# A change to a kernel

A Trainium2 kernel in raw Bass. Each change is traced through the code before it is run; then its result is given, and at the end why.

## The inputs

From the reference program:

~~~python
kernel_name = 'mk_gps_d4_gnn_r32_4ba3d9'
~~~

The reference program's inputs, by name, type and shape:

~~~text
x: float32 [3125, 256]
src: int32 [50000]
dst: int32 [50000]
edge_attr_128: float32 [50000, 128]
edge_type_2: int32 [50000]
L0_gnn_W1: float32 [256, 256]
L0_gnn_att_src1: float32 [4, 64]
L0_gnn_att_dst1: float32 [4, 64]
L0_gnn_b1: float32 [256]
L0_gnn_W2: float32 [256, 256]
L0_gnn_att_src2: float32 [4, 64]
L0_gnn_att_dst2: float32 [4, 64]
L0_gnn_b2: float32 [256]
L0_mix_Wq: float32 [256, 256]
L0_mix_bq: float32 [256]
L0_mix_Wk: float32 [256, 256]
L0_mix_bk: float32 [256]
L0_mix_Wv: float32 [256, 256]
L0_mix_bv: float32 [256]
L0_mix_Wfc: float32 [256, 256]
L0_mix_bfc: float32 [256]
L0_ffn_gate_w: float32 [256, 8]
L0_ffn_gate_b: float32 [8]
L0_ffn_W1: float32 [8, 256, 512]
L0_ffn_b1: float32 [8, 512]
L0_ffn_W2: float32 [8, 512, 256]
L0_ffn_b2: float32 [8, 256]
L1_gnn_W1: float32 [256, 256]
L1_gnn_W2: float32 [256, 256]
L1_mix_w_qkv: float32 [256, 768]
L1_mix_b_qkv: float32 [768]
L1_mix_kln_g: float32 [32]
L1_mix_kln_b: float32 [32]
L1_mix_vln_g: float32 [32]
L1_mix_vln_b: float32 [32]
L1_mix_w1: float32 [256, 256]
L1_mix_b1: float32 [256]
L1_mix_w2: float32 [256, 256]
L1_mix_b2: float32 [256]
L1_ffn_gate_w: float32 [256, 8]
L1_ffn_gate_b: float32 [8]
L1_ffn_w1: float32 [8, 256, 1024]
L1_ffn_b1: float32 [8, 1024]
L1_ffn_w2: float32 [8, 1024, 256]
L1_ffn_b2: float32 [8, 256]
L2_gnn_Wn: float32 [256, 256]
L2_gnn_bn: float32 [256]
L2_gnn_We: float32 [256, 128]
L2_gnn_be: float32 [256]
L2_gnn_attn: float32 [1, 1, 256]
L2_mix_W_qkv: float32 [256, 384]
L2_mix_W_out: float32 [128, 256]
L2_mix_b_out: float32 [256]
L2_ffn_gate_w: float32 [256, 16]
L2_ffn_gate_b: float32 [16]
L2_ffn_w1: float32 [16, 256, 512]
L2_ffn_b1: float32 [16, 512]
L2_ffn_w2: float32 [16, 512, 256]
L2_ffn_b2: float32 [16, 256]
L2_ffn_gamma: float32 [256]
L2_ffn_beta: float32 [256]
L3_gnn_Wk: float32 [2, 256, 256]
L3_gnn_Wq: float32 [2, 256, 256]
L3_gnn_Wv: float32 [2, 256, 256]
L3_gnn_Wa: float32 [2, 256, 256]
L3_gnn_Watt: float32 [2, 32, 2, 8, 8]
L3_gnn_Wmsg: float32 [2, 32, 2, 8, 8]
L3_gnn_pri: float32 [2, 32, 2]
L3_gnn_skip: float32 [2]
L3_mix_w_qkv: float32 [1536, 256]
L3_mix_w_out: float32 [256, 512]
L3_mix_b_out: float32 [256]
L3_ffn_router_w: float32 [8, 256]
L3_ffn_w1: float32 [8, 256, 256]
L3_ffn_b1: float32 [8, 256]
L3_ffn_w2: float32 [8, 256, 256]
L3_ffn_b2: float32 [8, 256]
~~~

## The kernel

This version passes the check below. Parts that the changes do not touch are left out, as marked.

~~~python
from contextlib import ExitStack
import concourse.bass as bass
from concourse import mybir
F32 = mybir.dt.float32
BF16 = mybir.dt.bfloat16
I32 = mybir.dt.int32
U32 = mybir.dt.uint32
ALU = mybir.AluOpType
ACT = mybir.ActivationFunctionType
AX = mybir.AxisListType
N, D, E = 3125, 256, 50000
P = 125
NT = N // P
ER = E // P
EG = 4
TE = 416
assert E // 128 + NT <= TE and TE % EG == 0
NG = TE // EG
# ... lines 19 to 29 left out
def later(i, n=2):
    return not isinstance(i, int) or i >= n
def piped(eng, count, stages, unroll=4):
# ... lines 33 to 39 left out
    last = count // unroll * unroll
# ... lines 41 to 47 left out
        self.nc, self.ins, self.out = nc, ins, out
# ... lines 49 to 53 left out
        self.core, self.nc, self.name = core, core.nc, name
# ... lines 55 to 66 left out
    def sb(self, name, shape, dt=F32):
        return self.ctx.enter_context(self.nc.sbuf_tensor(f"{self.name}_{name}", shape, dt))
    def psum(self, name, shape, dt=F32):
        return self.ctx.enter_context(self.nc.psum_tensor(f"{self.name}_{name}", shape, dt))
    def sem(self, name):
        self.sems.append(self.nc.alloc_semaphore(f"{self.name}_{name}"))
        return self.sems[-1]
    def block(self):
        return self.ctx.enter_context(self.nc.Block())
def constants(core, keep):
    core.ident = keep.sb("ident", [128, 128])
    core.ones = keep.sb("ones", [128, 128])
    core.tri = keep.sb("tri", [128, 128])
    core.low = keep.sb("low", [128, 128])
    core.iota = keep.sb("iota", [128, 128])
    core.iotap = keep.sb("iotap", [128, 1])
    core.minusp = keep.sb("minusp", [128, 1])
    with Phase(core, "const") as ph:
        made = ph.sem("made")
        block = ph.block()
# ... lines 87 to 99 left out
def sort_edges(core, keep):
    ins = core.ins
    core.e_src = keep.sb("e_src", [128, TE], I32)
    core.e_srct = keep.sb("e_srct", [128, TE], I32)
    core.e_row = keep.sb("e_row", [128, TE])
    core.e_loc = keep.sb("e_loc", [128, TE])
    core.e_first = keep.sb("e_first", [128, TE])
    core.t_dst = keep.sb("t_dst", [104, 4])
    core.t_open = keep.sb("t_open", [104, 4])
    core.e_ee = keep.sb("e_ee", [128, TE])
    core.e_blk = keep.sb("e_blk", [1, TE], I32)
    core.locrow = core.dram("locrow", (TE * 128,))
    core.locrow16 = core.dram("locrow16", (TE * 128,), BF16)
    core.resets = core.dram("resets", (2, TE, 128))
    core.chain = core.dram("chain", (3, 2 * TE))
# ... lines 115 to 119 left out
    G = 8
# ... lines 121 to 162 left out
            def _(gp):
                gp.memset(pad[:, :, :], 0)
                gp.drain()
                gp.memset(pad[:, :, 1:2], -1).then_inc(padded, 1)
# ... lines 167 to 180 left out
            def _(act):
                for i in range(2):
                    act.wait_ge(turned, i + 1)
                    act.copy(rowsb[:, i, :, :], pt[:, :, :]).then_inc(rows_out, 1)
# ... lines 185 to 210 left out
            total = ph.sb("total", [P, NT])
# ... lines 212 to 221 left out
            counted = ph.sem("counted")
            block = ph.block()
            @block.gpsimd
            def _(gp):
                gp.iota(io[:, :], [[1, TE]], 0, 0, allow_small_or_imprecise_dtypes=True).then_inc(counted, 1)
# ... lines 227 to 394 left out
    with Phase(core, "cols") as ph:
        R, J = 104, 4
# ... lines 397 to 401 left out
        row = ph.sb("row", [R, J, 128])
# ... lines 403 to 412 left out
        pt = ph.psum("pt", [R, J, 128])
        pc = ph.psum("pc", [128, 3, 512])
        loaded, cols, turned, rows, stored, windows = (ph.sem("loaded"), ph.sem("cols"), ph.sem("turned"), ph.sem("rows"),
                                                       ph.sem("stored"), ph.sem("windows"))
        made, back, flagged, flags_in, chained = (ph.sem("made"), ph.sem("back"), ph.sem("flagged"), ph.sem("flags_in"), ph.sem("chained"))
        block = ph.block()
# ... lines 419 to 519 left out
def blocks_of(core, engine, first, n):
    _, blks = core.nc.values_load_multi_w_load_instructions(
        core.e_blk[0:1, bass.ds(first, n)], engines=[engine], min_val=0, max_val=NT - 1,
        skip_runtime_bounds_check_because="sort_edges counts the blocks up, from 0 to at most NT - 1")
    return blks
def edge_pass(core, name, kind, H, CT, acc, refs, crow, table, idx, look=None):
    nc = core.nc
    NCH, R, HT = TE // CT, CT * H, CT // 2
    W = table.shape[1]
    F = D if kind == "hgt" else 0
    X = F + D
    WO = D + H + (H if kind == "gat" else 0)
    QT = 1 if kind == "ee" else CT // 4
    LT = BF16 if kind == "gat" else F32
    with Phase(core, name) as ph:
        ix = ph.sb("ix", [128, 8, CT], I32)
        g = ph.sb("g", [128, 4, CT, max(F + WO, W)])
        here = ph.sb("here", [128, 2, CT, P + 1])
# ... lines 538 to 544 left out
        rows = ph.psum("rows", [R, 512])
# ... lines 546 to 552 left out
            parts = ph.sb("parts", [P, NT, H, 3], BF16)
# ... lines 554 to 556 left out
        s_ix, s_parts = ph.sem("ix"), ph.sem("parts")
        s_g = [ph.sem(f"g{b}") for b in range(4)]
        s_loc = [ph.sem(f"loc{b}") for b in range(2)]
        s_mask = [ph.sem(f"mask{b}") for b in range(2)]
        s_kept = [ph.sem(f"kept{b}") for b in range(4)]
        s_hot, s_found, s_prod, s_raw, s_rows, s_top, s_back, s_x, s_ex, s_msg, s_here, s_out, s_staged, s_added = (
            ph.sem(n) for n in ("hot", "found", "prod", "raw", "rows", "top", "back", "x", "ex", "msg", "here", "out", "staged", "added"))
        block = ph.block()
# ... lines 565 to 568 left out
            def indices(k, b):
                gp.tensor_copy(ix[:, b, :], idx[:, bass.ds(k * CT, CT)]).then_inc(s_ix, 1)
            def gather(k, b):
                if later(k, 4):
                    gp.wait_ge(s_out, CT * (k - 3))
                gp.wait_ge(s_ix, k + 1)
                gp.nop(nofuse=True)
                for j in range(CT):
                    gp.indirect_dma_start(g[:, b % 4, j, 0:W], None, table,
                                          bass.IndirectOffsetOnAxis(ap=ix[:, b, j:j + 1].bitcast(U32), axis=0)).then_inc(s_g[b % 4], 16)
# ... lines 579 to 679 left out
        def _(v):
# ... lines 681 to 725 left out
            def edges_here(q):
                def body(k, b):
                    if q == 0 and later(k):
                        v.wait_ge(s_out, CT * (k - 1))
                    v.tensor_tensor(here[:, b % 2, 4 * q:4 * q + 4, :], core.iota[:, 0:P + 1].unsqueeze(1).to_broadcast([128, 4, P + 1]),
                                    core.e_row[:, bass.ds(k * CT + 4 * q, 4)].unsqueeze(2).to_broadcast([128, 4, P + 1]), ALU.is_equal
                                    ).then_inc(s_here, 1)
                return body
# ... lines 734 to 769 left out
            blks = [None] * CT
            def add(t):
                def body(k, b):
# ... lines 773 to 777 left out
                    slot = acc[:, bass.ds(blks[t], 1), 0:WO].rearrange("p o c -> p (o c)")
# ... lines 779 to 789 left out
def edge_join(core, name, H, CT, acc, refs, crow, tops):
    NCH, R, J = TE // CT, CT * H, 4
    WA = D + 2 * H
    WC = WA + (H + 1 if tops else 0)
    with Phase(core, name) as ph:
# ... lines 795 to 809 left out
        block = ph.block()
        @block.sync
        def _(sp):
            for i in range(3):
                sp.dma_start(rule[:, i, :], core.chain[i, :].partition_broadcast(H)).then_inc(loaded, 16)
            for j in range(J):
                sp.dma_start(part[:, j, 0:D + H], crow[104 * j:104 * j + 104, :]).then_inc(parts_in, 16)
# ... lines 817 to 835 left out
        def _(act):
            act.wait_ge(scaled, 1)
            act.activation(fac[:, 1:], fwd[:, :], ACT.Exp).then_inc(fac_ready, 1)
        @block.vector
        def _(v):
# ... lines 841 to 858 left out
            v.sem_inc(scaled, 1)
# ... lines 860 to 871 left out
            def one_hot(t):
                if t >= 2:
                    v.wait_ge(out_s, t - 1)
                v.tensor_tensor(hot[:, t % 2, :, :], core.iota[0:104, 0:P].unsqueeze(1).to_broadcast([104, J, P]),
                                at[:, t, :].unsqueeze(2).to_broadcast([104, J, P]), ALU.is_equal).then_inc(hot_s, 1)
            def put(t):
                v.wait_ge(out_s, t + 1)
                o = p_out[:, t % 2, :]
                a = acc[:, t, 0:D].rearrange("p (h c) -> p h c", h=H)
                v.scalar_tensor_tensor(out=a, in0=o[:, D + H:WA].unsqueeze(2).to_broadcast([P, H, D // H]), scalar=1.0, in1=a, op0=ALU.add, op1=ALU.mult)
                v.scalar_tensor_tensor(out=acc[:, t, D:D + H], in0=o[:, D + H:WA], scalar=1.0, in1=acc[:, t, D:D + H], op0=ALU.add, op1=ALU.mult)
                if tops:
                    v.tensor_scalar(keep[:, t % 2:t % 2 + 1], o[:, WA + H:WC], -1.0, 1.0, ALU.mult, ALU.add)
                v.drain()
                if tops:
                    v.scalar_tensor_tensor(out=acc[:, t, D + H:WA], in0=acc[:, t, D + H:WA], scalar=keep[:, t % 2:t % 2 + 1], in1=o[:, WA:WA + H],
                                           op0=ALU.mult, op1=ALU.add)
                v.tensor_tensor(acc[:, t, 0:D + H], acc[:, t, 0:D + H], o[:, 0:D + H], ALU.add)
                v.drain()
                v.sem_inc(joined, 1)
            one_hot(0)
            for t in range(NT):
# ... lines 894 to 955 stand in the diff
        block = ph.block()
        @block.sync
        def _(sp):
            with core.nc.allow_non_contiguous_dma(reason="short rows"):
                for dst, src in pairs:
                    sp.dma_start(dst, src).then_inc(moved, 16)
            sp.wait_ge(moved, 16 * len(pairs))
def on_vector(core, name, body):
    with Phase(core, name) as ph:
        block = ph.block()
        @block.vector
        def _(v):
            body(v)
            v.drain()
def on_scalar(core, name, body):
    with Phase(core, name) as ph:
        block = ph.block()
        @block.scalar
        def _(act):
            body(act)
            act.drain()
# ... lines 977 to 980 left out
def normalize(core, name, src, dst, G=1, gain=None):
    C = src.shape[2]
    W = C // G
    with Phase(core, name) as ph:
        st = ph.sb("st", [P, NT * G, 6])
        mv = ph.sb("mv", [P, NT * G, 2])
        ve = ph.sb("ve", [P, NT * G])
        sd = ph.sb("sd", [P, NT * G])
        rs = ph.sb("rs", [P, NT * G])
        TQ = 5 if C <= 512 else 1
        sq = ph.sb("sq", [P, 2, TQ, C])
# ... lines 992 to 995 left out
        block = ph.block()
        @block.vector
        def _(v):
# ... lines 999 to 1006 left out
            else:
# ... lines 1008 to 1014 left out
                for i in range(NT // TQ):
                    v.wait_ge(squared, i + 1)
                    v.tensor_reduce(ve[:, i * TQ * G:(i + 1) * TQ * G], sq[:, i % 2, :, :].rearrange("p t (g c) -> p (t g) c", g=G),
                                    AX.X, ALU.add).then_inc(taken, 1)
# ... lines 1019 to 1023 left out
            v.sem_inc(var, 1)
# ... lines 1025 to 1035 left out
        def _(act):
            for i in range(NT // TQ if G > 1 else 0):
                act.wait_ge(less, i + 1)
                if i >= 2:
                    act.wait_ge(taken, i - 1)
                act.activation(sq[:, i % 2, :, :], dst[:, i * TQ:(i + 1) * TQ, :], ACT.Square).then_inc(squared, 1)
            act.wait_ge(var, 1)
            act.activation(sd[:, :], ve[:, :], ACT.Sqrt).then_inc(root, 1)
def project(core, name, src, w, M, use, bias=None, table=None):
    mode, dst = use
    cuts = [(c, min(c + 512, M)) for c in range(0, M, 512)]
    with Phase(core, name) as ph:
        rows = ph.sb("rows", [P, 4, D])
        xt = ph.sb("xt", [128, 4, 2, P])
        pt = ph.psum("pt", [128, 2, 512])
# ... lines 1051 to 1054 left out
        s_rows, s_turn, s_xt, s_mm, s_used = ph.sem("rows"), ph.sem("turned"), ph.sem("xt"), ph.sem("mm"), ph.sem("used")
        ptv = pt[:, :, 0:2 * P].rearrange("c b (k p) -> c b k p", k=2)
        block = ph.block()
        @block.tensor
        def _(pe):
            def turn(t, b):
# ... lines 1061 to 1076 left out
        def _(act):
            def lay(t, b):
                act.wait_ge(s_turn, t + 1)
                if later(t, 4):
                    act.wait_ge(s_mm, t - 3)
                act.copy(xt[:, b, :, :], ptv[:, b % 2, :, :]).then_inc(s_xt, 1)
            each(act, NT, lay, 4, peel=True)
# ... lines 1084 to 1126 left out
def weights(core, ph, name, M, *srcs):
    w = ph.sb(name, [128, 2, M])
    pairs, c = [], 0
    for src in srcs:
        m = src.shape[1]
        pairs.append((w[:, :, c:c + m], src.rearrange("(k p) m -> p k m", p=128)))
        c += m
    move(core, f"{ph.name}_{name}_in", pairs)
    return w
def rowvec(core, ph, name, M, *srcs, parts=1):
    r = ph.sb(name, [parts, M])
    pairs, c = [], 0
    for src in srcs:
        m = src.shape[0]
        pairs.append((r[:, c:c + m], src.partition_broadcast(parts)))
        c += m
    move(core, f"{ph.name}_{name}_in", pairs)
    return r
# ... lines 1145 to 1172 left out
def gat(core, name, src, g, W, att_src, att_dst, b):
    H, CT = 4, 8
    ins = core.ins
    th, crow = core.dram(f"{name}_th", (N, D + H)), core.dram(f"{name}_crow", (TE, D + H))
    with Phase(core, name) as ph:
        acc = ph.sb("acc", [P, NT, D + 2 * H])
# ... lines 1179 to 1190 left out
        s_self, has, ref, f = (t[:, i, :, :] for i in range(4))
# ... lines 1192 to 1229 left out
def gram(core, name, kv, K, left, right, out, sums=None):
    C = K // 128
    W = kv.shape[2]
    with Phase(core, name) as ph:
        st = ph.sb("st", [P, 4, W])
        acc = ph.psum("acc", [128, 512])
        ones = ph.psum("ones", [128, 512])
        s_st, s_mm, s_all = ph.sem("st"), ph.sem("mm"), ph.sem("all")
        block = ph.block()
# ... lines 1239 to 1269 left out
        block = ph.block()
        @block.gpsimd
        def _(gp):
            gp.memset(a[:, :], scale).then_inc(s, 1)
            gp.wait_ge(s, 1)
            gp.affine_select(out=b[:, :].rearrange("p (b w) -> p b w", b=B), in_=a[:, :].rearrange("p (b w) -> p b w", b=B),
                             compare_op=ALU.is_ge, fill=0.0, base=0, pattern=[[-W, B], [0, W]], channel_multiplier=1).then_inc(s, 1)
            gp.wait_ge(s, 2)
            gp.affine_select(out=mask[:, :].rearrange("p (b w) -> p b w", b=B), in_=b[:, :].rearrange("p (b w) -> p b w", b=B),
                             compare_op=ALU.is_ge, fill=0.0, base=W - 1, pattern=[[W, B], [0, W]], channel_multiplier=-1)
def chain(core, name, steps):
    with Phase(core, name) as ph:
        acc = ph.psum("acc", [128, 512])
        mm_s, out_s = ph.sem("mm"), ph.sem("out")
        block = ph.block()
        @block.tensor
        def _(pe):
            for i, (to, col, terms, add) in enumerate(steps):
                if i:
                    pe.wait_ge(out_s, i)
                o = acc[0:to.shape[0], 0:to.shape[1]]
                for j, (lhs, rhs) in enumerate(terms):
                    mm = pe.matmul(o, lhs, rhs, start=(j == 0), stop=(j == len(terms) - 1))
                mm.then_inc(mm_s, 1)
# ... lines 1294 to 1315 left out
        block = ph.block()
        @block.tensor
        def _(pe):
            pe.wait_ge(s_v, 1)
            pe.transpose(pa[0:W, 0:P], top[:, :], core.ident[0:P, 0:P]).then_inc(s_p, 1)
            pe.wait_ge(s_v, 2)
            pe.transpose(pb[0:P, 0:W], wide[:, :], core.ident[0:W, 0:W]).then_inc(s_p, 1)
# ... lines 1323 to 1335 left out
def linear_mix(core, name, src, dst, mode, K, W, scale, kv_w, q_t, out_w, kv_b=None, q_b=None, out_b=None, prepare=None, sums=False):
    C = K // 128
    with Phase(core, name) as ph:
        a = ph.sb("a", [128, 2, D])
        cvec = ph.sb("cvec", [P, D])
        with Phase(core, f"{name}_kvs") as pk:
            g = pk.sb("g", [128, C, 128])
            m2 = pk.sb("m2", [128, C, D])
            mask = pk.sb("mask", [128, 128])
            qt = pk.sb("qt", [128, C, D])
# ... lines 1346 to 1350 left out
                bq = pk.sb("bq", [128, C])
# ... lines 1352 to 1361 left out
                kv = pv.sb("kv", [P, NT, 2 * K])
# ... lines 1363 to 1392 left out
def moe(core, name, x, out, TOP, NE, F, gate_w, gate_b, w1, b1, w2, b2, func, weigh, capacity=None):
    nc, ins = core.nc, core.ins
    TT = (TOP * N + 127 * NE) // 128
    FC = F // 128
    tx = core.dram(f"{name}_tx", (N, D))
    ty = core.dram(f"{name}_ty", (TT * 128, D))
    with Phase(core, name) as ph:
# ... lines 1400 to 1403 left out
            def _(sp):
                sp.dma_start(nodes(tx), x[:, :, :]).then_inc(s_tx, 16)
# ... lines 1406 to 1409 left out
        with Phase(core, f"{name}_route") as pr:
# ... lines 1411 to 1416 left out
            before = pr.sb("before", [P, NT + 1, NE])
# ... lines 1418 to 1420 left out
            kept = pr.sb("kept", [P, NT, TOP])
# ... lines 1422 to 1493 left out
                s_mm, s_io = pk.sem("mm"), pk.sem("io")
                block = pk.block()
                @block.gpsimd
                def _(gp):
                    gp.iota(io[:, :], [[1, TT]], 0, 0, allow_small_or_imprecise_dtypes=True)
                    gp.drain()
                    gp.sem_inc(s_io, 1)
                @block.tensor
                def _(pe):
                    pe.matmul(pa[:, 0:NT * NE], core.tri[0:P, 0:P], ohs[:, :, :].rearrange("p t e -> p (t e)"), start=True, stop=False)
                    pe.matmul(pa[:, 0:NT * NE], core.ones[0:P, 0:P], before[:, 0:NT, :].rearrange("p t e -> p (t e)"), start=False, stop=True)
                    pe.matmul(pb[:, 0:NE], core.ones[0:P, 0:P], before[:, NT, :], start=True, stop=True).then_inc(s_mm, 1)
# ... lines 1506 to 1550 left out
            with Phase(core, f"{name}_invert") as pk:
                NQ, TQ = 5, NT // 5
# ... lines 1553 to 1561 left out
                def _(pe):
                    for q in range(NQ):
                        pe.wait_ge(s_hot, q + 1)
                        for i in range(TQ * TOP):
                            mm = pe.matmul(p_tok[:, 0:2 * TT], low[:, q, i, :], high[:, q, i, :, :].rearrange("p w s -> p (w s)"),
                                           start=q == 0 and i == 0, stop=q == NQ - 1 and i == TQ * TOP - 1)
                    mm.then_inc(s_mm, 1)
# ... lines 1569 to 1590 left out
        with Phase(core, f"{name}_experts") as pe_:
            xg = pe_.sb("xg", [128, 4, D])
            xt = pe_.sb("xt", [128, 2, 2, 128])
# ... lines 1594 to 1597 left out
            ht = pe_.sb("ht", [128, 2, FC, 128])
# ... lines 1599 to 1602 left out
            s_turn, s_xt, s_up, s_ht, s_down, s_y = (pe_.sem("turn"), pe_.sem("xt"), pe_.sem("up"),
                                                           pe_.sem("ht"), pe_.sem("down"), pe_.sem("y"))
            s_b2 = pe_.sem("b2")
            s_x = [pe_.sem(f"x{b}") for b in range(4)]
            s_w = [pe_.sem(f"w{b}") for b in range(4)]
            s_o = [pe_.sem(f"o{b}") for b in range(4)]
# ... lines 1609 to 1622 left out
            def _(gp):
                def gather(t, b):
                    if later(t, 4):
                        gp.wait_ge(s_turn, t - 3)
                    gp.indirect_dma_start(xg[:, b, :], None, tx, bass.IndirectOffsetOnAxis(ap=tok[:, t:t + 1].bitcast(U32), axis=0)
                                          ).then_inc(s_x[b], 16)
                gp.wait_ge(s_tx, 16)
                for t in range(TT):
                    gather(t, t % 4)
            @block.tensor
            def _(pe):
                def turn(t, b):
# ... lines 1635 to 1640 left out
                def up(t, b):
# ... lines 1642 to 1650 left out
                def down(t, b):
# ... lines 1652 to 1659 left out
            def _(v):
                def lay(t, b):
                    v.wait_ge(s_turn, t + 1)
                    if later(t):
                        v.wait_ge(s_up, t - 1)
                    v.tensor_copy(xt[:, b % 2, :, :].rearrange("p k c -> p (k c)"), px[:, b % 2, 0:256]).then_inc(s_xt, 1)
                def result(t, b):
                    v.wait_ge(s_down, t + 1)
                    if later(t, 4):
                        v.wait_ge(s_o[b], 4 * (t - b) if not isinstance(t, int) else 16 * (t // 4))
                    e = v.value_load(te[0:1, bass.ds(t, 1)], min_val=0, max_val=NE - 1)
                    v.tensor_tensor(yb[:, b, :], py[:, b % 2, 0:D], b2s[:, bass.ds(e, 1), :].rearrange("p o c -> p (o c)"), ALU.add
                                    ).then_inc(s_y, 1)
# ... lines 1673 to 1675 left out
            def _(act):
                act.dma_start(b2s[:, :, :].rearrange("p e c -> p (e c)"), b2.rearrange("e c -> (e c)").partition_broadcast(128)).then_inc(s_b2, 16)
                def middle(t, b):
                    act.wait_ge(s_up, t + 1)
                    w_in(act, t, b)
                    if later(t):
                        act.wait_ge(s_down, t - 1)
# ... lines 1683 to 1685 left out
                    act.sem_inc(s_ht, 1)
                def put(t, b):
                    act.wait_ge(s_y, t + 1)
                    act.dma_start(ty[bass.ds(t * 128, 128), :], yb[:, b, :]).then_inc(s_o[b], 16)
                piped(act, TT, [(0, middle), (2, put)])
                for b in range(4):
                    act.wait_ge(s_o[b], 16 * ((TT - b + 3) // 4))
        with Phase(core, f"{name}_combine") as pc:
# ... lines 1694 to 1699 left out
            def _(gp):
                def gather(t, b):
                    if later(t, 4):
                        gp.wait_ge(s_used, t - 3)
                    for k in range(TOP):
                        gp.indirect_dma_start(y[:, b, k, :], None, ty, bass.IndirectOffsetOnAxis(ap=pos[:, t, k:k + 1].bitcast(U32), axis=0)
                                              ).then_inc(s_in[b], 16)
# ... lines 1707 to 1709 left out
            def _(v):
                def add(t, b):
                    v.wait_ge(s_in[b], 16 * TOP * (t // 4 + 1) if isinstance(t, int) else 4 * TOP * (t - b + 4))
# ... lines 1713 to 1722 left out
def add_to(core, name, x, *parts):
    def body(v):
        for p in parts:
            v.tensor_tensor(x[:, :, :], x[:, :, :], p[:, :, :], ALU.add)
            v.drain()
    on_vector(core, name, body)
def layer0(core, x, xn):
    ins = core.ins
    normalize(core, "l0_norm", x, xn)
    with Phase(core, "l0") as ph:
        g = ph.sb("g", [P, NT, D + 8])
        gat(core, "l0_gat1", xn, g, "L0_gnn_W1", "L0_gnn_att_src1", "L0_gnn_att_dst1", "L0_gnn_b1")
        gat(core, "l0_gat2", g, g, "L0_gnn_W2", "L0_gnn_att_src2", "L0_gnn_att_dst2", "L0_gnn_b2")
        add_to(core, "l0_add", x, g[:, :, 0:D])
    linear_mix(core, "l0_mix", xn, x, "add", D, 32, 1.0 / N, ins["L0_mix_kv"], ins["L0_mix_Wq"], ins["L0_mix_WfcT"],
               kv_b=(ins["L0_mix_bk"], ins["L0_mix_bv"]), q_b=ins["L0_mix_bq"], out_b=ins["L0_mix_bfc"])
def layer0_ffn(core, x, xn):
    ins = core.ins
    normalize(core, "f0_norm", x, xn)
    with Phase(core, "f0") as ph:
        g = ph.sb("g", [P, NT, D])
        moe(core, "f0_moe", xn, g, 2, 8, 512, ins["L0_ffn_gate_w"], ins["L0_ffn_gate_b"], ins["L0_ffn_W1"], ins["L0_ffn_b1"],
# ... lines 1745 to 1789 stand in the diff
    with Phase(core, "f1") as ph:
        g = ph.sb("g", [P, NT, D])
        moe(core, "f1_moe", xn, g, 1, 8, 1024, ins["L1_ffn_gate_w"], ins["L1_ffn_gate_b"], ins["L1_ffn_w1"], ins["L1_ffn_b1"],
            ins["L1_ffn_w2"], ins["L1_ffn_b2"], ACT.Relu, "probs", capacity=-(-5 * N // 4 // 8) if (5 * N) % 32 == 0 else 5 * N // 32 + 1)
        with Phase(core, "f1_fix") as pf:
            m = pf.sb("m", [P, NT, D], I32)
            c = pf.sb("c", [P, 3])
            def finite(v):
                for i, val in enumerate((0.0, 1e4, -1e4)):
                    v.memset(c[:, i:i + 1], val)
                for i, (op, bound) in enumerate(((ALU.not_equal, None), (ALU.is_gt, 3.4028234663852886e38), (ALU.is_lt, -3.4028234663852886e38))):
                    if bound is None:
                        v.tensor_tensor(m[:, :, :], g[:, :, :], g[:, :, :], op)
# ... lines 1803 to 1807 left out
            on_vector(core, "f1_finite", finite)
        add_to(core, "f1_add", x, g)
def layer2(core, x, xn):
    ins = core.ins
    normalize(core, "l2_norm", x, xn)
    CT = 8
    table, crow = core.dram("l2_table", (N, D + 2)), core.dram("l2_crow", (TE, D + 1))
    with Phase(core, "l2") as ph:
        acc = ph.sb("acc", [P, NT, D + 2])
# ... lines 1817 to 1842 left out
def layer2_ffn(core, x, xn):
    ins = core.ins
    normalize(core, "f2_norm", x, xn)
    with Phase(core, "f2") as ph:
# ... lines 1847 to 1850 left out
        gain = ph.sb("gain", [P, 2, D])
# ... lines 1852 to 1854 left out
def hgt(core, name, l, src, dst):
    ins = core.ins
    H, CT = 32, 4
    table, crow = core.dram(f"{name}_tkm", (N, 2, 2 * D)), core.dram(f"{name}_crow", (TE, D + H))
    with Phase(core, name) as ph:
# ... lines 1860 to 1862 left out
        with Phase(core, f"{name}_mats") as pm:
# ... lines 1864 to 1880 left out
                def _(gp):
                    gp.affine_select(out=hot[:, :].rearrange("h (b w) -> h b w", w=8), in_=core.ones[0:16, :].rearrange("h (b w) -> h b w", w=8),
                                     compare_op=ALU.is_equal, fill=0.0, base=0, pattern=[[-1, 16], [0, 8]], channel_multiplier=1)
                    gp.drain()
            on_scalar(core, f"{name}_alpha", lambda act: act.activation(alpha[:, 0:1], alpha[:, 0:1], ACT.Sigmoid))
            chain(core, f"{name}_pcol", [(pcol[:, :], None, [(hot[:, :], pri[:, :])], None)])
            def spread(v):
# ... lines 1888 to 1902 left out
        with Phase(core, f"{name}_edges") as pe:
            best = pe.sb("best", [P, NT, H])
            acc = pe.sb("acc", [P, NT, D + H])
# ... lines 1906 to 1929 left out
def layer3(core, x, xn):
    ins = core.ins
    normalize(core, "l3_norm", x, xn)
    with Phase(core, "l3") as ph:
        kept = core.dram("l3_x", (N, D))
# ... lines 1935 to 1944 left out
    ins = core.ins
# ... lines 1946 to 1952 left out
def build(nc, ins, out, layers=LAYERS, x_in=None):
    core = Core(nc, ins, out)
    with Phase(core, "keep") as keep:
        x = keep.sb("x", [P, NT, D])
        xn = keep.sb("xn", [P, NT, D])
# ... lines 1958 to 2003 left out
    arrays, ins = {}, {}
    for name, a in lay_out(inputs).items():
        arrays[f"in_{name}"] = a
        ins[name] = nc.dram_tensor(f"in_{name}", a.shape, mybir.dt.from_np(a.dtype), kind="ExternalInput").ap()
# ... lines 2008 to 2010 left out
~~~

## The check

Each version is built for the chip and then run in the instruction-level simulator with its race detector on. The run must end, and the outputs must be finite and agree with the reference within bounds. A version can fail by a data race, a semaphore race, a deadlock, NaN or inf, wrong values, a read of memory that it has not written, or a refusal by the build. The simulator fills memory that was never written with NaN and refuses most reads of bytes that still belong to an earlier tile.

## Change 1, to the kernel above

~~~diff
--- before.py
+++ after.py
@@ -894,62 +894,6 @@
                 if t + 1 < NT:
                     one_hot(t + 1)
                 put(t)
-def edge_sums(core, name, acc, table, idx):
-    nc = core.nc
-    with Phase(core, name) as ph:
-        ix = ph.sb("ix", [128, 8, EG], I32)
-        g = ph.sb("g", [128, 4, EG, D])
-        here = ph.sb("here", [128, 4, EG, P])
-        out = ph.psum("out", [P, EG, 512])
-        s_ix = ph.sem("ix_ready")
-        s_g = [ph.sem(f"g_in{b}") for b in range(4)]
-        s_here, s_out, s_added = ph.sem("here"), ph.sem("out"), ph.sem("added")
-        block = ph.block()
-        @block.gpsimd
-        def _(gp):
-            def indices(i, b):
-                gp.tensor_copy(ix[:, b, :], idx[:, bass.ds(i * EG, EG)]).then_inc(s_ix, 1)
-            def gather(i, b):
-                if later(i, 4):
-                    gp.wait_ge(s_out, EG * (i - 3))
-                gp.wait_ge(s_ix, i + 1)
-                gp.nop(nofuse=True)
-                for j in range(EG):
-                    gp.indirect_dma_start(g[:, b % 4, j, :], None, table,
-                                          bass.IndirectOffsetOnAxis(ap=ix[:, b, j:j + 1].bitcast(U32), axis=0)).then_inc(s_g[b % 4], 16)
-            piped(gp, NG, [(0, indices), (1, gather)], 8)
-        @block.tensor
-        def _(pe):
-            def total(i, b):
-                pe.wait_ge(s_here, i + 1)
-                pe.wait_ge(s_g[b], 16 * EG * (i // 4 + 1) if isinstance(i, int) else 4 * EG * (i - b + 4))
-                for j in range(EG):
-                    if later(i, 1):
-                        pe.wait_ge(s_added, EG * (i - 1) + j + 1)
-                    pe.matmul(out[:, j, 0:D], here[:, b, j, :], g[:, b, j, :], start=True, stop=True).then_inc(s_out, 1)
-            piped(pe, NG, [(1, total)])
-        @block.vector
-        def _(v):
-            v.memset(acc[:, :, :], 0.0)
-            v.drain()
-            def edges_here(i, b):
-                if later(i, 4):
-                    v.wait_ge(s_out, EG * (i - 3))
-                v.tensor_tensor(here[:, b, :, :], core.iota[:, 0:P].unsqueeze(1).to_broadcast([128, EG, P]),
-                                core.e_loc[:, bass.ds(i * EG, EG)].unsqueeze(2).to_broadcast([128, EG, P]), ALU.is_equal
-                                ).then_inc(s_here, 1)
-            blks = [None] * EG
-            def add_tile(j):
-                def add(i, b):
-                    if j == 0:
-                        blks[:] = blocks_of(core, mybir.EngineType.DVE, i * EG, EG)
-                    slot = acc[:, bass.ds(blks[j], 1), :].rearrange("p o c -> p (o c)")
-                    v.wait_ge(s_out, EG * i + j + 1)
-                    if j or later(i, 1):
-                        v.wait_ge(s_added, EG * i + j)
-                    v.tensor_tensor(slot, slot, out[:, j, 0:D], ALU.add).then_inc(s_added, 1)
-                return 2, add
-            piped(v, NG, [(1, edges_here)] + [add_tile(j) for j in range(EG)])
 def move(core, name, pairs):
     with Phase(core, name) as ph:
         moved = ph.sem("moved")
@@ -1745,45 +1689,305 @@
             ins["L0_ffn_W2"], ins["L0_ffn_b2"], ACT.Gelu, "probs")
         add_to(core, "f0_add", x, g)
 def layer1(core, x, xn):
-    ins = core.ins
+    nc, ins = core.nc, core.ins
     normalize(core, "l1_norm", x, xn)
     table = core.dram("l1_table", (N, D))
     with Phase(core, "l1") as ph:
-        g = ph.sb("g", [P, NT, D])
-        with Phase(core, "l1_w") as pw:
-            w = weights(core, pw, "w", D, ins["L1_gnn_W2T"])
-            project(core, "l1_rows", xn, w, D, ("copy", g), table=table)
-        edge_sums(core, "l1_sum", g, table, core.e_src)
-        with Phase(core, "l1_v") as pw:
-            w = weights(core, pw, "w", D, ins["L1_gnn_W1T"])
-            project(core, "l1_self", xn, w, D, ("add", g))
-        def relu_add(v):
-            v.scalar_tensor_tensor(out=x[:, :, :], in0=g[:, :, :], scalar=0.0, in1=x[:, :, :], op0=ALU.max, op1=ALU.add)
-        on_vector(core, "l1_relu", relu_add)
-        with Phase(core, "l1_gain") as pg:
-            gain = pg.sb("gain", [P, 2, 512])
-            small = pg.sb("small", [P, 4, 32])
-            move(core, "l1_gains", [(small[:, i, :], ins[f"L1_mix_{n}"].partition_broadcast(P))
-                                    for i, n in enumerate(("kln_g", "vln_g", "kln_b", "vln_b"))])
-            def spread(v):
+        acc = ph.sb("acc", [P, NT, D])
+        xt = ph.sb("xt", [128, NT, 2, P])
+        wkv = ph.sb("wkv", [128, 2, 512])
+        bkv = ph.sb("bkv", [P, 512])
+        gain = ph.sb("gain", [P, 2, 512])
+        qt = ph.sb("qt", [128, 2, D])
+        bq = ph.sb("bq", [128, 2])
+        w1 = ph.sb("w1", [128, 2, D])
+        w2 = ph.sb("w2", [128, 2, D])
+        b1 = ph.sb("b1", [128, 2])
+        b2 = ph.sb("b2", [1, D])
+        mask = ph.sb("mask", [128, 128])
+        s_w = ph.sem("w")
+        with Phase(core, "l1_pre") as pw:
+            wp = pw.sb("wp", [128, 2, 2 * D])
+            small = pw.sb("small", [P, 4, 32])
+            means = pw.sb("means", [128, 2, 16, 1])
+            bmeans = pw.sb("bmeans", [P, 16, 1])
+            rows = pw.sb("rows", [P, 4, D])
+            pt = pw.psum("pt", [128, 2, 512])
+            out = pw.psum("out", [P, 2, 2, 512])
+            s_wp, s_turn, s_xt, s_mm, s_row, s_self, s_kept = (
+                pw.sem(n) for n in ("wp", "turn", "xt", "mm", "row", "self", "kept"))
+            s_kept = [pw.sem(f"kept{b}") for b in range(4)]
+            head_mask(core, "l1_mask", mask, 32, 1.0 / N)
+            block = pw.block()
+            @block.sync
+            def _(sp):
+                sp.dma_start(wp[:, :, 0:D], ins["L1_gnn_W2T"].rearrange("(k p) m -> p k m", p=128)).then_inc(s_wp, 16)
+                sp.dma_start(wp[:, :, D:2 * D], ins["L1_gnn_W1T"].rearrange("(k p) m -> p k m", p=128)).then_inc(s_wp, 16)
+                with nc.allow_non_contiguous_dma(reason="short rows"):
+                    sp.dma_start(wkv[:, :, :], ins["L1_mix_kv"].rearrange("(k p) m -> p k m", p=128)).then_inc(s_w, 16)
+                    sp.dma_start(bkv[:, :], ins["L1_mix_kv_b"].partition_broadcast(P)).then_inc(s_w, 16)
+                    for i, n in enumerate(("kln_g", "vln_g", "kln_b", "vln_b")):
+                        sp.dma_start(small[:, i, :], ins[f"L1_mix_{n}"].partition_broadcast(P)).then_inc(s_w, 16)
+                    sp.dma_start(qt[:, :, :], ins["L1_mix_WqT"].rearrange("(c p) i -> p c i", p=128)).then_inc(s_w, 16)
+                    sp.dma_start(bq[:, :], ins["L1_mix_q_b"].rearrange("(c p) -> p c", p=128)).then_inc(s_w, 16)
+                    sp.dma_start(w1[:, :, :], ins["L1_mix_w1"].rearrange("(k p) m -> p k m", p=128)).then_inc(s_w, 16)
+                    sp.dma_start(w2[:, :, :], ins["L1_mix_w2"].rearrange("(k p) m -> p k m", p=128)).then_inc(s_w, 16)
+                    sp.dma_start(b1[:, :], ins["L1_mix_b1"].rearrange("(c p) -> p c", p=128)).then_inc(s_w, 16)
+                    sp.dma_start(b2[:, :], ins["L1_mix_b2"].rearrange("(o c) -> o c", o=1)).then_inc(s_w, 16)
+                for t in range(NT):
+                    sp.wait_ge(s_row, t + 1)
+                    sp.dma_start(table[P * t:P * t + P, :], rows[:, t % 4, :]).then_inc(s_kept[t % 4], 16)
+                for b in range(4):
+                    sp.wait_ge(s_kept[b], 16 * ((NT - b + 3) // 4))
+            @block.tensor
+            def _(pe):
+                for i in range(NT + 2):
+                    if i < NT:
+                        if i >= 2:
+                            pe.wait_ge(s_xt, i - 1)
+                        for k in range(2):
+                            mm = pe.transpose(pt[:, i % 2, P * k:P * k + P], xn[:, i, 128 * k:128 * k + 128], core.ident[0:P, 0:P])
+                        mm.then_inc(s_turn, 1)
+                    t = i - 2
+                    if t >= 0:
+                        if t == 0:
+                            pe.wait_ge(s_wp, 32)
+                        pe.wait_ge(s_xt, t + 1)
+                        if t >= 2:
+                            pe.wait_ge(s_row, t - 1)
+                            pe.wait_ge(s_self, t - 1)
+                        for h in range(2):
+                            for k in range(2):
+                                mm = pe.matmul(out[:, t % 2, h, 0:D], xt[:, t, k, :], wp[:, k, D * h:D * h + D], start=k == 0, stop=k == 1)
+                        mm.then_inc(s_mm, 1)
+            @block.scalar
+            def _(act):
+                for i in range(NT + 3):
+                    if i < NT:
+                        act.wait_ge(s_turn, i + 1)
+                        act.copy(xt[:, i, :, :].rearrange("p k c -> p (k c)"), pt[:, i % 2, 0:2 * P]).then_inc(s_xt, 1)
+                    t = i - 3
+                    if t >= 0:
+                        act.wait_ge(s_mm, t + 1)
+                        act.copy(acc[:, t, :], out[:, t % 2, 1, 0:D]).then_inc(s_self, 1)
+            @block.vector
+            def _(v):
+                for t in range(NT):
+                    v.wait_ge(s_mm, t + 1)
+                    if t >= 4:
+                        v.wait_ge(s_kept[t % 4], 16 * (t // 4))
+                    v.tensor_copy(rows[:, t % 4, :], out[:, t % 2, 0, 0:D]).then_inc(s_row, 1)
+                v.wait_ge(s_w, 192)
                 for i in range(4):
                     v.tensor_copy(gain[:, i // 2, 256 * (i % 2):256 * (i % 2) + 256].rearrange("p (h c) -> p h c", c=32),
                                   small[:, i:i + 1, :].to_broadcast([P, 8, 32]))
-            on_vector(core, "l1_spread", spread)
-            linear_mix(core, "l1_mix", xn, g, "copy", D, 32, 1.0 / N, ins["L1_mix_kv"], ins["L1_mix_WqT"], None,
-                       kv_b=(ins["L1_mix_kv_b"],), q_b=ins["L1_mix_q_b"],
-                       prepare=lambda kv: normalize(core, "l1_kvn", kv, kv, G=16, gain=gain))
-        add_to(core, "l1_ret", g, xn)
-        with Phase(core, "l1_h") as ph2:
-            h = ph2.sb("h", [P, NT, D])
-            w = weights(core, ph2, "w", D, ins["L1_mix_w1"])
-            w2 = weights(core, ph2, "w2", D, ins["L1_mix_w2"])
-            b1 = rowvec(core, ph2, "b1", D, ins["L1_mix_b1"], parts=P)
-            b2 = rowvec(core, ph2, "b2", D, ins["L1_mix_b2"], parts=P)
-            project(core, "l1_up", g, w, D, ("copy", h), bias=b1)
-            on_scalar(core, "l1_gelu", lambda act: act.activation(h[:, :, :], h[:, :, :], ACT.Gelu))
-            project(core, "l1_down", h, w2, D, ("add", x), bias=b2)
-        add_to(core, "l1_bias", x, xn)
+                g3 = wkv[:, :, :].rearrange("p k (h c) -> p (k h) c", c=32)
+                m3 = means[:, :, :, :].rearrange("p k h o -> p (k h) o")
+                b3 = bkv[:, :].rearrange("p (h c) -> p h c", c=32)
+                v.tensor_reduce(m3, g3, AX.X, ALU.add)
+                v.tensor_reduce(bmeans[:, :, :], b3, AX.X, ALU.add)
+                v.drain()
+                v.scalar_tensor_tensor(out=g3, in0=m3.to_broadcast([128, 32, 32]), scalar=-1.0 / 32, in1=g3, op0=ALU.mult, op1=ALU.add)
+                v.scalar_tensor_tensor(out=b3, in0=bmeans[:, :, :].to_broadcast([P, 16, 32]), scalar=-1.0 / 32, in1=b3, op0=ALU.mult, op1=ALU.add)
+                v.drain()
+        with Phase(core, "l1_edges") as pe_:
+            RB = 8
+            ix = pe_.sb("ix", [128, 8, EG], I32)
+            g = pe_.sb("g", [128, RB, EG, D])
+            here = pe_.sb("here", [128, 4, EG, P])
+            y = pe_.sb("y", [P, 4, 512])
+            sq = pe_.sb("sq", [P, 2, 512])
+            ve = pe_.sb("ve", [P, 4, 16])
+            sd = pe_.sb("sd", [P, 4, 16])
+            gm = pe_.sb("gm", [128, 2, 128])
+            m2 = pe_.sb("m2", [128, 2, D])
+            a = pe_.sb("a", [128, 2, D])
+            cvec = pe_.sb("cvec", [128, 2])
+            ret = pe_.sb("ret", [128, 2, 2, P])
+            ht = pe_.sb("ht", [128, 2, 2, P])
+            out = pe_.psum("out", [P, EG, 512])
+            side = pe_.psum("side", [128, 4, 512])
+            s_ix, s_here, s_out, s_added = (pe_.sem(n) for n in ("ix_ready", "here", "out", "added"))
+            s_g = [pe_.sem(f"g_in{b}") for b in range(RB)]
+            s_kv, s_y, s_sq, s_ve, s_sd, s_ln, s_gram, s_gm, s_a, s_av = (
+                pe_.sem(n) for n in ("kv", "y", "sq", "ve", "sd", "ln", "gram", "gm", "a", "av"))
+            s_o, s_ret, s_up, s_ht, s_down, s_x = (pe_.sem(n) for n in ("o", "ret", "up", "ht", "down", "x"))
+            block = pe_.block()
+            SPAN = 46
+            kv_at = {1 + SPAN * t // NT: t for t in range(NT)}
+            out_at = {56 + SPAN * t // NT: t for t in range(NT)}
+            CHAIN = 2 + SPAN * (NT - 1) // NT + 4
+            assert CHAIN + 3 <= 56 and 56 + SPAN * (NT - 1) // NT + 4 <= NG + 1
+            @block.gpsimd
+            def _(gp):
+                def indices(i, b):
+                    if later(i, RB):
+                        gp.wait_ge(s_out, EG * (i - RB + 1))
+                    gp.tensor_copy(ix[:, b, :], core.e_src[:, bass.ds(i * EG, EG)]).then_inc(s_ix, 1)
+                def gather(i, b):
+                    gp.wait_ge(s_ix, i + 1)
+                    gp.nop(nofuse=True)
+                    for j in range(EG):
+                        gp.indirect_dma_start(g[:, b, j, :], None, table,
+                                              bass.IndirectOffsetOnAxis(ap=ix[:, b, j:j + 1].bitcast(U32), axis=0)).then_inc(s_g[b], 16)
+                piped(gp, NG, [(1, gather), (0, indices)], 8)
+            @block.tensor
+            def _(pe):
+                for i in range(NG + 2):
+                    if i < NG:
+                        pe.wait_ge(s_here, i + 1)
+                        pe.wait_ge(s_g[i % RB], 16 * EG * (i // RB + 1))
+                        for j in range(EG):
+                            if i:
+                                pe.wait_ge(s_added, EG * (i - 1) + j + 1)
+                            pe.matmul(out[:, j, 0:D], here[:, i % 4, j, :], g[:, i % RB, j, :], start=True, stop=True).then_inc(s_out, 1)
+                    if i in kv_at:
+                        t = kv_at[i]
+                        if t:
+                            pe.wait_ge(s_y, t)
+                        for k in range(2):
+                            mm = pe.matmul(side[0:P, 0, :], xt[:, t, k, :], wkv[:, k, :], start=k == 0, stop=k == 1)
+                        mm.then_inc(s_kv, 1)
+                    if i - 4 in kv_at:
+                        t = kv_at[i - 4]
+                        pe.wait_ge(s_ln, t + 1)
+                        for c in range(2):
+                            mm = pe.matmul(side[:, 1, 128 * c:128 * c + 128], y[:, t % 4, 128 * c:128 * c + 128], y[:, t % 4, 256 + 128 * c:256 + 128 * c + 128],
+                                           start=t == 0 and c == 0, stop=t == NT - 1 and c == 1, skip_group_check=True)
+                        mm.then_inc(s_gram, 1)
+                    if i == CHAIN + 1:
+                        pe.wait_ge(s_gm, 1)
+                        for r in range(2):
+                            for c in range(2):
+                                pe.matmul(side[:, 2, D * r:D * r + D], qt[:, c, 128 * r:128 * r + 128], m2[:, c, :], start=c == 0, stop=c == 1)
+                        for r in range(2):
+                            for c in range(2):
+                                mm = pe.matmul(side[:, 3, r:r + 1], m2[:, c, 128 * r:128 * r + 128], bq[:, c:c + 1], start=c == 0, stop=c == 1)
+                        mm.then_inc(s_a, 1)
+                    if i in out_at:
+                        t = out_at[i]
+                        pe.wait_ge(s_av, 1) if t == 0 else pe.wait_ge(s_ret, t)
+                        for r in range(2):
+                            for k in range(2):
+                                mm = pe.matmul(side[:, 0, P * r:P * r + P], a[:, k, 128 * r:128 * r + 128], xt[:, t, k, :], start=k == 0, stop=k == 1)
+                        mm.then_inc(s_o, 1)
+                    if i - 2 in out_at:
+                        t = out_at[i - 2]
+                        pe.wait_ge(s_ret, t + 1)
+                        if t:
+                            pe.wait_ge(s_ht, t)
+                        for r in range(2):
+                            for k in range(2):
+                                mm = pe.matmul(side[:, 1, P * r:P * r + P], w1[:, k, 128 * r:128 * r + 128], ret[:, t % 2, k, :], start=k == 0, stop=k == 1)
+                        mm.then_inc(s_up, 1)
+                    if i - 3 in out_at:
+                        t = out_at[i - 3]
+                        pe.wait_ge(s_ht, t + 1)
+                        if t:
+                            pe.wait_ge(s_x, t)
+                        for r in range(2):
+                            pe.matmul(side[0:P, 3, 0:D], ht[:, t % 2, r, :], w2[:, r, :], start=r == 0, stop=False)
+                        pe.matmul(side[0:P, 3, 0:D], core.ones[0:1, 0:P], b2[:, :], start=False, stop=True).then_inc(s_down, 1)
+            @block.scalar
+            def _(act):
+                for i in range(NG + 2):
+                    if i - 1 in kv_at:
+                        t = kv_at[i - 1]
+                        act.wait_ge(s_y, t + 1)
+                        if t >= 2:
+                            act.wait_ge(s_ve, t - 1)
+                        act.activation(sq[:, t % 2, :], y[:, t % 4, :], ACT.Square).then_inc(s_sq, 1)
+                    if i - 2 in kv_at:
+                        t = kv_at[i - 2]
+                        act.wait_ge(s_ve, t + 1)
+                        act.activation(sd[:, t % 4, :], ve[:, t % 4, :], ACT.Sqrt).then_inc(s_sd, 1)
+                    if i - 2 in out_at:
+                        t = out_at[i - 2]
+                        act.wait_ge(s_up, t + 1)
+                        if t >= 2:
+                            act.wait_ge(s_down, t - 1)
+                        for r in range(2):
+                            act.activation(ht[:, t % 2, r, :], side[:, 1, P * r:P * r + P], ACT.Gelu, bias=b1[:, r:r + 1])
+                        act.drain()
+                        act.sem_inc(s_ht, 1)
+            @block.vector
+            def _(v):
+                def edges_here(i):
+                    if i >= 4:
+                        v.wait_ge(s_out, EG * (i - 3))
+                    v.tensor_tensor(here[:, i % 4, :, :], core.iota[:, 0:P].unsqueeze(1).to_broadcast([128, EG, P]),
+                                    core.e_loc[:, i * EG:i * EG + EG].unsqueeze(2).to_broadcast([128, EG, P]), ALU.is_equal).then_inc(s_here, 1)
+                def add(i):
+                    blks = blocks_of(core, mybir.EngineType.DVE, i * EG, EG)
+                    for j in range(EG):
+                        slot = acc[:, bass.ds(blks[j], 1), :].rearrange("p o c -> p (o c)")
+                        v.wait_ge(s_out, EG * i + j + 1)
+                        if i or j:
+                            v.wait_ge(s_added, EG * i + j)
+                        v.tensor_tensor(slot, slot, out[:, j, 0:D], ALU.add).then_inc(s_added, 1)
+                edges_here(0)
+                for i in range(NG + 2):
+                    if i + 1 < NG:
+                        edges_here(i + 1)
+                    if 1 <= i <= NG:
+                        add(i - 1)
+                    if i - 1 in kv_at:
+                        t = kv_at[i - 1]
+                        v.wait_ge(s_kv, t + 1)
+                        if t >= 4:
+                            v.wait_ge(s_gram, t - 3)
+                        v.tensor_tensor(y[:, t % 4, :], side[0:P, 0, :], bkv[:, :], ALU.add).then_inc(s_y, 1)
+                        v.tensor_tensor(x[:, t, :], x[:, t, :], xn[:, t, :], ALU.add)
+                    if i - 2 in kv_at:
+                        t = kv_at[i - 2]
+                        v.wait_ge(s_sq, t + 1)
+                        v.tensor_reduce(ve[:, t % 4, :], sq[:, t % 2, :].rearrange("p (h c) -> p h c", c=32), AX.X, ALU.add)
+                        v.drain()
+                        v.tensor_scalar(ve[:, t % 4, :], ve[:, t % 4, :], 1.0 / 32, 1e-5, ALU.mult, ALU.add).then_inc(s_ve, 1)
+                    if i - 3 in kv_at:
+                        t = kv_at[i - 3]
+                        v.wait_ge(s_sd, t + 1)
+                        v.reciprocal(sd[:, t % 4, :], sd[:, t % 4, :])
+                        v.drain()
+                        y3 = y[:, t % 4, :].rearrange("p (h c) -> p h c", c=32)
+                        v.tensor_tensor(y3, y3, sd[:, t % 4, :].unsqueeze(2).to_broadcast([P, 16, 32]), ALU.mult)
+                        v.drain()
+                        v.tensor_tensor(y[:, t % 4, :], y[:, t % 4, :], gain[:, 0, :], ALU.mult)
+                        v.drain()
+                        v.tensor_tensor(y[:, t % 4, :], y[:, t % 4, :], gain[:, 1, :], ALU.add).then_inc(s_ln, 1)
+                    if i == CHAIN:
+                        v.memset(m2[:, :, :], 0.0)
+                        v.wait_ge(s_gram, NT)
+                        for c in range(2):
+                            v.tensor_tensor(gm[:, c, :], side[:, 1, 128 * c:128 * c + 128], mask[:, :], ALU.mult)
+                        v.drain()
+                        for c in range(2):
+                            v.tensor_copy(m2[:, c, 128 * c:128 * c + 128], gm[:, c, :])
+                        v.drain()
+                        v.sem_inc(s_gm, 1)
+                    if i == CHAIN + 2:
+                        v.wait_ge(s_a, 1)
+                        v.tensor_copy(a[:, :, :].rearrange("p r c -> p (r c)"), side[:, 2, :])
+                        v.tensor_copy(cvec[:, :], side[:, 3, 0:2])
+                        v.drain()
+                        v.sem_inc(s_av, 1)
+                    if i - 1 in out_at:
+                        t = out_at[i - 1]
+                        v.wait_ge(s_o, t + 1)
+                        if t >= 2:
+                            v.wait_ge(s_up, t - 1)
+                        for r in range(2):
+                            o = v.scalar_tensor_tensor(out=ret[:, t % 2, r, :], in0=side[:, 0, P * r:P * r + P], scalar=cvec[:, r:r + 1], in1=xt[:, t, r, :],
+                                                       op0=ALU.add, op1=ALU.add)
+                        o.then_inc(s_ret, 1)
+                    if i - 4 in out_at:
+                        t = out_at[i - 4]
+                        v.wait_ge(s_down, t + 1)
+                        v.tensor_tensor(x[:, t, :], x[:, t, :], side[0:P, 3, 0:D], ALU.add).then_inc(s_x, 1)
+                v.wait_ge(s_added, TE)
+                v.drain()
+                v.scalar_tensor_tensor(out=x[:, :, :], in0=acc[:, :, :], scalar=0.0, in1=x[:, :, :], op0=ALU.max, op1=ALU.add)
+                v.drain()
 def layer1_ffn(core, x, xn):
     ins = core.ins
     normalize(core, "f1_norm", x, xn)
~~~

### Trace

1. Hunks, in order.
 - Hunk 1 deletes `edge_sums`, with its `s_ix`, `s_g`, `s_here`, `s_out`, `s_added` waits.
 - Hunk 2 rewrites `layer1`. Phase `l1` holds `acc`, `xt`, weights, `mask`, `s_w`. Phase `l1_pre` makes the table rows, the self term, and centred `wkv`/`bkv` (PSUM `pt` 2 banks, `out` 4). Phase `l1_edges` runs edge sums, k/v normalisation, gram, mix and feed-forward, unrolled (PSUM `out` 4 banks, `side` 4).

2. Space. The visible keep phase is x and xn 51200, five [128,128] tiles 2560, six TE tiles 9984, `e_blk` 1664, small 40: 65448 bytes. `l1` adds acc 25600, xt 25000, wkv 4096, bkv 2048, gain 4096, qt, w1 and w2 6144, b2 1024, mask 512, small 16: 68536. `l1_edges` adds g 32768, here 8000, y 8192, sq 4096, ix 128, ve and sd 512, gm 1024, m2 and a 4096, cvec 8, ret and ht 4000: 62824. The sum is 196808 against the Trainium skill's usable space of about 208 KiB, about 15.8 KiB over. PSUM is exactly 8 banks. Unseen keep tiles cannot be counted.

3. `l1_pre`, PE and ACT. Transpose i waits `s_xt >= i-1`, so tile i-2 has left `pt[i%2]`. Matmul t, in trip t+2, waits `s_row` and `s_self` at t-1, so both readers of `out[t%2]` are done. At i=4, t=2 needs `s_self >= 1`: ACT trip 3, needing turn 3 and mm 0, both earlier on PE. The last PE trip 26 does t=24; ACT trip 27 does its copy. DVE and ACT read different banks (h=0, h=1). No cycle.

4. `l1_pre`, DMA counts. `s_w`: wkv, bkv, four small, qt, bq, w1, w2, b1, b2 are 12, so 192 matches, and the total is awaited. Rows slot t%4 waits `16*(t//4)`: t=4 waits 16 on slot 0's own semaphore. SP ends with 7,6,6,6 completions, so the table has landed before the edge block. The in-place centring of `wkv` follows `v.wait_ge(s_w, 192)` and a drain separates means from use. `m3` is [128,32,1] and broadcasts to [128,32,32]; g3 merges k and h since 16*32=512. The `[..,1]` reduce output is a builder risk only in principle: element counts agree.

5. Does the gather overwrite a g slot in use? The guard moved to `indices`: `gp.wait_ge(s_out, EG * (i - RB + 1))`. At i=8 it waits 4, which is all of group 0. Gather 8 comes a step later on the same sequencer and waits `s_ix >= 9`. The same wait frees `ix[b]`, since matmul 0 followed `s_g[0] >= 64`, and those DMAs had read ix. Group i waits `64*(i//8+1)`; at i=103, slot 7, 832 = 13*64. The next set of DMAs on a slot starts only after the old count was consumed. `piped` is largely left out; unroll 8 makes b equal i%8 as PE assumes.

6. Edge sums. `edges_here(i)` waits matmuls of i-4, matching four `here` slots. PE waits `s_added >= 4*(i-1)+j+1` before rewriting bank j, and DVE waits `4*i+j+1` before reading it. Each add waits the preceding one, so repeated `acc` slots are ordered. There is no memset now: acc starts as the W1 self term, written for all 25 t. Final count 416 = TE.

7. Schedule constants. kv_at runs 1..45 (46*24//25=44), out_at 56..100, CHAIN=50. Both asserts hold: 53<=56, 104<=105. The last gram is PE trip 49, last normalisation DVE trip 48, last down PE 103, last x add DVE 104, within range(106). Keys step by 1 or 2, so none collides.

8. Deadlock? PE trip i needs DVE trip i's `add(i-1)` and `s_y`, `s_ret`, `s_x` from DVE trip at most i. DVE trip i needs `s_kv`, `s_o`, `s_down` from PE at most i-1. Square is ACT kv+1 after DVE's y in trip kv+1; variance is DVE kv+2; Sqrt ACT kv+2; scaling DVE kv+3; gram PE kv+4. `s_gram >= t-3` for t=4 (kv 8) needs gram 0 at PE 5, against DVE 9. Gelu's ACT trip needs PE's up in the same trip and PE's down waits the previous ACT trip. Every edge points back.

9. Reuse of small tiles. `y[t%4]` is freed by the gram wait. `sq[t%2]` is freed by `s_ve >= t-1`, whose increment follows the reduce and a drain. sd is rewritten by ACT only after `s_ve >= t+5`, later on DVE than the drained read. `ret[t%2]` waits up of t-2, `ht[t%2]` waits down of t-2.

10. PSUM side bank 1: gram starts only at t=0, c=0; c=1 has start False. The skill says `first_mm` clears the whole 2 KiB bank's bits, so columns 128..255 overwrite first and then add. No other start enters bank 1 until up, which waits `s_ret`, after DVE read the gram. Bank 0 passes from kv to out through `s_av`; bank 3 from cvec to down through `s_ht`. In bank 3 r=1's start clears bits of a finished r=0 group, keeping data.

11. `o.then_inc(s_ret, 1)` sits on the second of two undrained DVE writes. Can PE read r=0 early? VectorE's queue is strict FIFO, and the skill says the next op does not start until the pipe empties, with an increment firing on completion. The missing visibility fence concerns reading with no semaphore; here PE waits on the second op. It is the thinnest link, though an order is supported.

12. Values. A = Wq^T M from `qt` and `m2`, cvec = M^T bq, ret = A^T x + cvec + x in transposed form, Gelu with per-partition b1, then w2 and a ones-row b2. x gains xn once, the feed-forward once, and max(acc,0) after a drain. gain rows follow kln_g, vln_g | kln_b, vln_b. Centring weights and bias equals centring kv. The old eps lies in unseen lines, as does `head_mask`'s header, whose call gives 32 and 1/N, matching W and scale.

13. Operands: each DVE op has one PSUM input; GpSimd touches none; matmuls are at most 512 columns. The unrolled `blocks_of` makes 416 register loads, whose allocation is unseen.

14. Weighing: no fault is certain. The riskiest access is the g slot refill, closed by the `s_out` wait in `indices`; then the pair in step 11 and register pressure in step 13. A pass is expected.

Verdict before the run: it passes the check (chance of passing: 77 in 100).

### Result

The version passed the check. It also gave the right result on a Trainium2 chip.

## Why change 1 passed

A near version failed with a data race:

~~~text
RaceCondition: Single-core race (core 0)
WRITE(l1_edges_ix) without proper synchronization with prior op READ(l1_edges_ix) that updates l1_edges_g_in0 to 16, but this WRITE only waited on l1_edges_g_in0 >= 0 since its last clear or decrement (80 increments before that are not counted).
Prior Instruction I-17067 :  PL DMACopy out=[dt.float32@l1_edges_g_set:[[8192, 128], [1, 256]]] in=[dt.float32@l1_table_set:[[256, 3125], [1, 256]], dt.uint32@l1_edges_ix_set:[[32, 128], [1, 1]], R[Pool_last_index_17065]] queue=qPoolDynamic mode=Copy oob_is_err=True cce_op=AluOpType.bypass single_packet=False ant_dge_precooked=False  update:S[l1_edges_g_in0]+=16
[cut]
~~~

From that version to this one:

~~~diff
--- before.py
+++ after.py
@@ -1822,8 +1822,8 @@
             def _(gp):
                 def indices(i, b):
+                    if later(i, RB):
+                        gp.wait_ge(s_out, EG * (i - RB + 1))
                     gp.tensor_copy(ix[:, b, :], core.e_src[:, bass.ds(i * EG, EG)]).then_inc(s_ix, 1)
                 def gather(i, b):
-                    if later(i, RB):
-                        gp.wait_ge(s_out, EG * (i - RB + 1))
                     gp.wait_ge(s_ix, i + 1)
                     gp.nop(nofuse=True)
@@ -1831,5 +1831,5 @@
                         gp.indirect_dma_start(g[:, b, j, :], None, table,
                                               bass.IndirectOffsetOnAxis(ap=ix[:, b, j:j + 1].bitcast(U32), axis=0)).then_inc(s_g[b], 16)
-                piped(gp, NG, [(0, indices), (1, gather)], 8)
+                piped(gp, NG, [(1, gather), (0, indices)], 8)
             @block.tensor
             def _(pe):
@@ -1938,4 +1938,5 @@
                             v.wait_ge(s_gram, t - 3)
                         v.tensor_tensor(y[:, t % 4, :], side[0:P, 0, :], bkv[:, :], ALU.add).then_inc(s_y, 1)
+                        v.tensor_tensor(x[:, t, :], x[:, t, :], xn[:, t, :], ALU.add)
                     if i - 2 in kv_at:
                         t = kv_at[i - 2]
@@ -1985,5 +1986,4 @@
                         v.tensor_tensor(x[:, t, :], x[:, t, :], side[0:P, 3, 0:D], ALU.add).then_inc(s_x, 1)
                 v.wait_ge(s_added, TE)
-                v.tensor_tensor(x[:, :, :], x[:, :, :], xn[:, :, :], ALU.add)
                 v.drain()
                 v.scalar_tensor_tensor(out=x[:, :, :], in0=acc[:, :, :], scalar=0.0, in1=x[:, :, :], op0=ALU.max, op1=ALU.add)
~~~

The easiest place to break was `ix`, eight slots of gather offsets. `indices(i)` writes slot `i % 8` while the indirect DMAs of group i-8, issued earlier on the same Pool queue, may still be reading it. The rule, from the skill's DMA page: the completion semaphore shows that a DMA has finished; issue order does not.

The line that holds it is `gp.wait_ge(s_out, EG * (i - RB + 1))`, now inside `indices` before `gp.tensor_copy(ix[:, b, :], ...)`. At i=8 it asks for 4, all of group 0. PE reached those matmuls only after `pe.wait_ge(s_g[i % RB], 16 * EG * (i // RB + 1))`, 64 for group 0, so its four DMAs had finished.

In the near version that wait stood in `gather`, and `(0, indices)` was listed first; `piped` is left out, so the counts here take list order as run order. Before `indices(i)` the newest wait was then that of `gather(i-2)`, which covers groups up to i-10. The message names this pair: a write of `l1_edges_ix` against the read by I-17067, ordered only by `l1_edges_g_in0 >= 0`.

Swapping the stages alone would bring `gather(i-1)`'s wait ahead and cover groups up to i-9, one short (not run). The moved wait also protects `g`, because `gather(i)` follows it in program order through `s_ix`.

The trace in hindsight. The forecast was right. Step 5 decided it: it tied `ix` reuse to the wait in `indices` and to `s_g[0] >= 64`.

Step 2's "about 15.8 KiB over" is wrong as worded: 196808 lies about 16,000 bytes under the usable space of about 208 KiB.

Step 11's "the next op does not start until the pipe empties" omits the skill's exception: an op that is not held starts earlier.

Step 12's "A = Wq^T M" is misnamed: the matmul gives qt^T M, and `qt` holds `L1_mix_WqT`.

Step 13's "each DVE op has one PSUM input" is wrong: `edges_here` has none; one is the most.

Steps 5, 12 and 13 leaned on left-out lines (`piped`, the old eps and `head_mask`, register allocation). The pass settles the build doubts of steps 2 and 13; the chip showed no harm from step 11.

To carry over. When a gather's slot-reuse wait is placed or moved in a staged Pool loop, check that it precedes the write of the offset tile as well as the refill of the data tile, and count which group it covers at that write, because queued DMAs still read their offsets.
